# A change to a kernel

A Trainium2 kernel in raw Bass. Each change is traced through the code before it is run; then its result is given, and at the end why.

## The inputs

From the reference program:

~~~python
kernel_name = 'mk_adj_resnorm_d2_adj_r2_b4ab22'
_drawn_inputs = setup_inputs
def setup_inputs(seed: int=0):
    np.random.seed(seed)
    _w = jnp.asarray
    def _rec_inputs():
        import jax
        import jax.numpy as jnp
        _gk = jax.random.key(seed)
        x = -0.0002928 + 1 * jax.random.normal(jax.random.fold_in(_gk, 1), (8, 1024, 128), jnp.float32)
        _w = (1.0 + jnp.arange(1024, dtype=jnp.float32)) ** (-0.5)
        _w = _w / _w.mean()
        _pij = jnp.clip(0.00390625 * _w[:, None] * _w[None, :], 0.0, 1.0)
        _a = jax.random.uniform(jax.random.fold_in(_gk, 2), (1024, 1024)) < _pij
        adj = _a.astype(jnp.int32)
        return (x, adj)
    x, adj = _rec_inputs()
    def _L0_gnn_setup():
        import jax, jax.numpy as jnp
        import numpy as np
        NEG_BIG = -9000000000000000.0
        key = jax.random.key(seed)
        k1, k2, k3, k4 = jax.random.split(key, 4)
        bs, N, Fin, Fout = (8, 1024, 128, 128)
        x = jax.random.normal(k1, (bs, N, Fin), dtype=jnp.float32)
        adj = jax.random.randint(k2, (N, N), 0, 2, dtype=jnp.int32)
        W = jax.random.normal(k3, (Fin, Fout), dtype=jnp.float32) * (1.414 / np.sqrt(Fin))
        a = jax.random.normal(k4, (2 * Fout, 1), dtype=jnp.float32) * 0.1
        return {'x': x, 'adj': adj, 'W': W, 'a': a}
    _L0_gnn_all = _L0_gnn_setup()
    _L0_gnn_in = {k: v for k, v in _L0_gnn_all.items() if k in ('W', 'a')}
    del _L0_gnn_all
    def _L1_gnn_setup():
        import jax, jax.numpy as jnp
        import numpy as np
        ALPHA = 0.2
        EPS = 1e-06
        key = jax.random.key(seed)
        ks = jax.random.split(key, 8)
        B, N, D, H = (2, 1024, 128, 8)
        dh = D // H
        x = jax.random.normal(ks[0], (B, N, D), dtype=jnp.float32)
        adj = jax.random.randint(ks[1], (N, N), 0, 2, dtype=jnp.int32)
        adj = jnp.maximum(adj, jnp.eye(N, dtype=jnp.int32))
        p = jax.random.uniform(ks[2], (B, N, N), dtype=jnp.float32)
        prior = p / jnp.sum(p, axis=-1, keepdims=True)
        W = jax.random.normal(ks[3], (H, D, dh), dtype=jnp.float32) * (1.0 / np.sqrt(D))
        a_src = jax.random.normal(ks[4], (H, dh), dtype=jnp.float32) * (1.0 / np.sqrt(dh))
        a_dst = jax.random.normal(ks[5], (H, dh), dtype=jnp.float32) * (1.0 / np.sqrt(dh))
        beta_tilde = jnp.ones((), dtype=jnp.float32)
        W_out = jax.random.normal(ks[6], (D, D), dtype=jnp.float32) * (1.0 / np.sqrt(D))
        return {'x': x, 'adj': adj, 'prior': prior, 'W': W, 'a_src': a_src, 'a_dst': a_dst, 'beta_tilde': beta_tilde, 'W_out': W_out}
    _L1_gnn_all = _L1_gnn_setup()
    _L1_gnn_in = {k: v for k, v in _L1_gnn_all.items() if k in ('W', 'a_src', 'a_dst', 'beta_tilde', 'W_out')}
    del _L1_gnn_all
    return {'x': x, 'adj': adj, 'L0_gnn_W': _L0_gnn_in['W'], 'L0_gnn_a': _L0_gnn_in['a'], 'L1_gnn_W': _L1_gnn_in['W'], 'L1_gnn_a_src': _L1_gnn_in['a_src'], 'L1_gnn_a_dst': _L1_gnn_in['a_dst'], 'L1_gnn_beta_tilde': _L1_gnn_in['beta_tilde'], 'L1_gnn_W_out': _L1_gnn_in['W_out']}
def setup_inputs(seed=0):
    import zlib
    import numpy as np
    out = dict(_drawn_inputs(seed))
    spreads = {}
    factors = {}
    for name, (base, spread) in spreads.items():
        noise = np.random.default_rng([zlib.crc32(name.encode()), seed]).standard_normal(out[name].shape)
        drawn = base * np.exp(spread * noise) if base else spread * noise
        out[name] = jnp.asarray(drawn.astype(out[name].dtype))
    for name, factor in factors.items():
        out[name] = (out[name] * factor).astype(out[name].dtype)
    return out
~~~

## The kernel

This version passes the check below. Parts that the changes do not touch are left out, as marked.

~~~python
import concourse.bass as bass
from concourse import mybir
from contextlib import ExitStack
F32 = mybir.dt.float32
BF16 = mybir.dt.bfloat16
U8 = mybir.dt.uint8
FP8 = mybir.dt.float8e4
I32 = mybir.dt.int32
ALU = mybir.AluOpType
ACT = mybir.ActivationFunctionType
AX = mybir.AxisListType
RMAX = bass.bass_isa.ReduceOp.max
P = 128
BS, N, D, H = 8, 1024, 128, 8
NT = N // P
DH = D // H
NH = BS * H
KW = DH + 1
VW = 2 * KW
SLOPE = 0.2
LN_EPS = 1e-5
LOG_EPS = 1e-6
STEEP = 2.0 ** 60
EDGE_SHIFT = 5
EDGE_BYTE = 1 << EDGE_SHIFT
EDGE = 0.125
AC = (5, 7, 5, 5, 5, 7, 5, 6)
NC = 4
ACT_X1T, ACT_PROJ = 2, 5
DVE_NORM, DVE_PROJ = 2, 5
DVE_FINISH1, DVE_NORM1 = 5, 7
PE_X1T = 3
class Links:
    def __init__(self, eng, sem, per):
        self.eng, self.sem, self.per = eng, sem, per
    def begin(self, b):
        self.b, self.k = b, 0
    def link(self, ins):
        self.k += 1
        ins.then_inc(self.sem, 1)
        self.eng.wait_ge(self.sem, self.b * self.per + self.k)
    def end(self):
        assert self.k == self.per, (self.k, self.per)
def gnn_kernel(nc, x, adj, w0, a0, w1, a_src, a_dst, beta, w_out, out):
    ctx = ExitStack()
    with ctx:
        def sb(name, shape, dt=F32, where=ctx):
            return where.enter_context(nc.sbuf_tensor(name, shape, dt))
        def sem(name):
            return ctx.enter_context(nc.semaphore(name))
        x1_dram = nc.dram_tensor("x1_scratch", (BS, N, D), F32, kind="Internal").ap()
        es_dram = nc.dram_tensor("es_scratch", (NH, N), F32, kind="Internal").ap()
# ... lines 53 to 59 left out
        Wa1 = sb("Wa1", [P, P])
        W1 = sb("W1", [P, D + 2 * H])
        WoT = sb("WoT", [P, D])
        xp = sb("xp", [P, NT, BS * D])
        edes = sb("edes", [P, NT, 2, NH])
        csum3 = sb("csum3", [P, NH, VW, 3], BF16)
        csr = sb("csr", [1, D])
        crow0 = [sb(f"crow0{q}", [P, 3, D + 1], BF16) for q in range(2)]
        BD = sb("BD", [P, NT, NH, 2])
        R1 = sb("R1", [P, NT, NH])
        cmps = sb("cmps", [P, NH, 2, NT])
        cmph = [sb(f"cmph{q}", [P, 2, NT]) for q in range(4)]
        edp = sb("edp", [P, NT, NH])
        esm = sb("esm", [P, NT, NH])
        Dexp = sb("Dexp", [P, NT, NH])
        m64 = sb("m64", [P, NH])
        M64 = sb("M64", [P, NH])
        lp = sb("lp", [P, 1])
        tiny = sb("tiny", [P, 8])
        stats = sb("stats", [P, NT, 6])
# ... lines 80 to 82 left out
        lneps = sb("lneps", [P, NT])
# ... lines 84 to 86 left out
        idle = sb("idle", [P, 1])
        idle_v = sb("idle_v", [P, 1])
        L0 = ExitStack()
        Pt = [sb(f"Pt{q}", [P, NT, N], F32, L0) for q in range(2)]
        xin = [sb(f"xin{q}", [P, NT, D], F32, L0) for q in range(2)]
        xres0 = [sb(f"xres0{q}", [P, NT, D], F32, L0) for q in range(2)]
        hA = [sb(f"hA{q}", [P, NT, D + 1], F32, L0) for q in range(2)]
        x1b = sb("x1b", [P, NT, D], F32, L0)
        xT = sb("xT", [P, N], F32, L0)
        Rb = sb("Rb", [P, N], F32, L0)
        hp = [sb(f"hp{q}", [P, NT, D], F32, L0) for q in range(2)]
        et = sb("et", [P, NT, D], F32, L0)
        es_row = sb("es_row", [H, N], F32, L0)
        csx = [sb(f"csx_{q}", [P, 1], F32, L0) for q in range(2)]
# ... lines 101 to 116 left out
        C = [sb(f"C{q}", [P, NT, N], U8) for q in range(2)]
        srow = [sb(f"srow{q}", [P, N]) for q in range(4)]
        Hm = [sb(f"Hm{q}", [P, NT, N], FP8) for q in range(2)]
        V = [sb(f"V{q}", [P, NT, VW, 3]) for q in range(4)]
        sb("pad", [P, (2 * N * NT - 4 * 3 * VW * NT * 4) // 4])
        C += [sb(f"C{q}", [P, NT, N], U8) for q in range(2, NC)]
        xres = sb("xres", [P, NT, D])
        hT = sb("hT", [P, N])
        Sb = sb("Sb", [P, NT, H, VW])
        hc = sb("hc", [P, NT, D])
        yout = sb("yout", [P, NT, D])
        XT = ctx.enter_context(nc.psum_tensor("XT", [P, 1024], F32))
        HH = ctx.enter_context(nc.psum_tensor("HH", [P, 3, 512], F32))
        OUT = ctx.enter_context(nc.psum_tensor("OUT", [P, 3, 512], F32))
        cs0_ps = HH[0:1, 2, 258:386]
        cs1_ps = HH[0:1, 2, 300:428]
        acc = [HH[:, 0:2, :], OUT[:, 0:2, :]]
        TP = XT
        OPb = [HH[:, 2, :], OUT[:, 2, :]]
        def third(t, w):
            return [(t[:, 0:2, 0:3 * w].rearrange("p k (t w) -> p k t w", w=w), 0, 6),
                    (t[:, 2, 0:2 * w].rearrange("p (t w) -> p t w", w=w), 6, 8)]
        adj_ld = [sem(f"adj_ld{s}") for s in range(4)]
        w_ld, const_ok = sem("w_ld"), sem("const_ok")
        gi_ok, gT_ps, gt_ok, gtn_ok = sem("gi_ok"), sem("gT_ps"), sem("gt_ok"), sem("gtn_ok")
        deg_ps, empty_ok = sem("deg_ps"), sem("empty_ok")
        wT_ps, wT_ok, wa_ps, w_ok = sem("wT_ps"), sem("wT_ok"), sem("wa_ps"), sem("w_ok")
# ... lines 144 to 149 left out
        relu_ok, P_ok, out_ps, out_rd, min_ok, elu_ok = [sem(n) for n in
            ("relu_ok", "P_ok", "out_ps", "out_rd", "min_ok", "elu_ok")]
        rs_ok, rs1_ok = sem("rs_ok"), sem("rs1_ok")
        mv_ok, x1_ok, x1_st, x1T_ps, x1T_ok = [sem(n) for n in
            ("mv_ok", "x1_ok", "x1_st", "x1T_ps", "x1T_ok")]
        xp_ps, xp_ok, ed_ok, es_ps, es_ok, es_st = [sem(n) for n in
            ("xp_ps", "xp_ok", "ed_ok", "es_ps", "es_ok", "es_st")]
        f_lnk, m_lnk, n_lnk, p_lnk, pf_lnk, pm_lnk = [sem(n) for n in
            ("f_lnk", "m_lnk", "n_lnk", "p_lnk", "pf_lnk", "pm_lnk")]
        pad_ok, cmp_ok = sem("pad_ok"), sem("cmp_ok")
        ed_mx, ed_gmx, edp_ok, bexp_ok, head_ok, z_lnk = [sem(n) for n in
            ("ed_mx", "ed_gmx", "edp_ok", "bexp_ok", "head_ok", "z_lnk")]
        srow_ld = [sem(f"srow_ld{q}") for q in range(4)]
        V_ok, v_lnk, ccmp_a, ccmp_v, hm_ok, hd_ps, red_ok = [sem(n) for n in
            ("V_ok", "v_lnk", "ccmp_a", "ccmp_v", "hm_ok", "hd_ps", "red_ok")]
        hc_ok, hT_ps, hT_ok, op_ps, op_rd, y_ok, y_st, xres_ld = [sem(n) for n in
            ("hc_ok", "hT_ps", "hT_ok", "op_ps", "op_rd", "y_ok", "y_st", "xres_ld")]
        k_lnk, t_lnk, mv1_ok, pt_lnk = [sem(n) for n in ("k_lnk", "t_lnk", "mv1_ok", "pt_lnk")]
        x_t = x.rearrange("b (t p) d -> b p t d", p=P)
        x1_t = x1_dram.rearrange("b (t p) d -> b p t d", p=P)
        out_t = out.rearrange("b (t p) d -> b p t d", p=P)
        adj_t = adj.rearrange("(t p) j -> t p j", p=P)
        N_W = 8
        def l0_steps(eng, body):
            body(0, 0, 0)
            body(1, 1, 0)
            with eng.Fori(0, (BS - 4) // 2) as t:
                body(t * 2 + 2, 0, t + 1)
                body(t * 2 + 3, 1, t + 1)
            body(BS - 2, 0, BS // 2 - 1)
            body(BS - 1, 1, BS // 2 - 1)
        def is_first(b):
            return isinstance(b, int) and b == 0
        def before(b, n):
            return isinstance(b, int) and b < n
        def is_last(b):
            return isinstance(b, int) and b == BS - 1
        block = ctx.enter_context(nc.Block())
        @block.sync
        def _(sp):
# ... lines 190 to 213 left out
            def store_es(b):
                sp.wait_ge(es_ok, b + 1)
                sp.dma_start(es_dram[bass.ds(b * H, H), :], es_row[:]).then_inc(es_st, 16)
            def store_x1(b):
                sp.wait_ge(x1_ok, b + 1)
                sp.dma_start(x1_t[bass.ds(b, 1)].rearrange("o p t d -> (o p) t d")
                             if not isinstance(b, int) else x1_t[b], x1b[:]).then_inc(x1_st, 16)
            def step(b, q):
                if not (isinstance(b, int) and b >= BS - 2):
                    load_in(b, q)
                if not before(b, 2):
                    store_es(b - 2)
                if not is_first(b):
                    store_x1(b - 1)
                    if not is_last(b):
                        load_res(b - 1, 1 - q)
# ... lines 230 to 232 left out
                step(t * 2 + 2, 0)
                step(t * 2 + 3, 1)
            step(BS - 2, 0)
            step(BS - 1, 1)
            sp.wait_ge(es_st, 16)
            sp.wait_ge(cmp_ok, 1)
            sp.wait_ge(out_ps, BS - 1)
            def load_row(b, h):
                n = b * H + h
                if not (isinstance(b, int) and n < 4):
                    sp.wait_ge(ccmp_a, n - 3)
                    sp.wait_ge(ccmp_v, n - 3)
                sp.dma_start(srow[h % 4][:], es_dram[bass.ds(n, 1), :].rearrange("o n -> (o n)")
                             .partition_broadcast(P)).then_inc(srow_ld[h % 4], 16)
                sp.dma_start(cmph[h % 4][:].rearrange("p k t -> p (k t)"),
                             cmps[:, bass.ds(n, 1), :, :].rearrange("p o k t -> p (o k t)")).then_inc(srow_ld[h % 4], 16)
            for h in range(4):
                load_row(0, h)
            store_es(6)
            store_x1(7)
            store_es(7)
            for h in range(4, H):
                load_row(0, h)
            sp.wait_ge(es_st, 16 * BS)
            with sp.Fori(1, BS) as b:
                for h in range(H):
                    load_row(b, h)
        @block.gpsimd
        def _(pool):
            pool.memset(ident[:], 0.0).then_inc(set_lnk, 1)
            pool.wait_ge(set_lnk, 1)
# ... lines 264 to 275 left out
            for q in range(2):
                pool.memset(crow0[q][0:1, 0, D:D + 1], float(N))
                pool.memset(hA[q][:, :, D:D + 1], 1.0)
            pool.memset(emptyb[:], 0.0).then_inc(pad_ok, 1)
            pf = Links(pool, pf_lnk, 1)
            pm = Links(pool, pm_lnk, 1)
            def front(b):
                pf.begin(b)
                pool.wait_ge(mx_ok, b + 1)
                if not is_first(b):
                    pool.wait_ge(R_ok, b)
                pool.tensor_tensor(idle[:], lneps[:, 0:1], lneps[:, 0:1], ALU.add)
                pf.link(pool.partition_all_reduce(smax[:, 1:2], smax[:, 0:1], P, RMAX))
                pool.tensor_tensor(smax[:, 2:3], smax[:, 1:2], rslope[:], ALU.mult).then_inc(gmx_ok, 1)
                pf.end()
            def rsqrt(links, b, ready, done):
                links.begin(b)
                pool.wait_ge(ready, b + 1)
                links.link(pool.tensor_tensor(rstd_e[:], mv[:, :, 1], lneps[:], ALU.add))
                pool.tensor_tensor(rstd[:], rstd_e[:], mhalf[:], ALU.pow).then_inc(done, 1)
                links.end()
            front(0)
            pool.memset(csum3[:], 0.0).then_inc(set_lnk, 1)
            pool.wait_ge(set_lnk, 5)
            pool.memset(csum3[0:1, :, VW - 1, 0], float(N)).then_inc(pad_ok, 1)
            def step(b, q, _):
                if not is_last(b):
                    front(b + 1)
                if not is_first(b):
                    rsqrt(pm, b - 1, mv_ok, rs_ok)
            l0_steps(pool, step)
            rsqrt(pm, BS - 1, mv_ok, rs_ok)
            pool.wait_ge(ed_mx, 1)
            pool.partition_all_reduce(M64[:], m64[:], P, RMAX).then_inc(ed_gmx, 1)
            pool.wait_ge(head_ok, 1)
            vl = Links(pool, v_lnk, 2)
            def values(b, h):
                n = b * H + h
                vl.begin(n)
                if not (isinstance(b, int) and n < 4):
                    pool.wait_ge(hd_ps, n - 3)
                v = V[h % 4]
                bdn = BD[:, :, bass.ds(n, 1), :].rearrange("p t o k -> p t (o k)")
                f0 = bass.ds(b * D + h * DH, DH)
                vk = v[:, :, :, 0].rearrange("p t (k f) -> p t k f", k=2)
                for k in range(2):
                    pool.tensor_tensor(vk[:, :, k, 0:DH], xp[:, :, f0],
                                       bdn[:, :, k:k + 1].to_broadcast([P, NT, DH]), ALU.mult)
                vl.link(pool.tensor_copy(vk[:, :, :, DH:KW].rearrange("p t k o -> p t (k o)"), bdn))
                hi = v[:].bitcast(BF16).rearrange("p t f (k u) -> p (t f) k u", u=2)[:, :, :, 1]
                w = v[:].rearrange("p t f k -> p (t f) k")
                vl.link(pool.tensor_tensor(w[:, :, 1], w[:, :, 0], hi[:, :, 0], ALU.subtract))
                pool.tensor_tensor(w[:, :, 2], w[:, :, 1], hi[:, :, 1], ALU.subtract).then_inc(V_ok, 1)
                vl.end()
            pt = Links(pool, pt_lnk, 1)
            def l1_batch(b):
                for h in range(H):
                    values(b, h)
                    if h == H - 1 and not is_first(b):
                        rsqrt(pt, b - 1, mv1_ok, rs1_ok)
            l1_batch(0)
            with pool.Fori(1, BS) as b:
# ... lines 338 to 340 left out
        def _(act):
# ... lines 342 to 352 left out
            def negate_mask(t0, t1):
                a.activation(GtN[:, t0:t1, :], Gt[:, t0:t1, :], ACT.Copy, scale=-1.0, saturate=False)\
                 .then_inc(gtn_ok, 1)
            bdl = Links(act, bd_lnk, 3)
            def copy_xT(b, q):
                act.wait_ge(xT_ps, b + 1)
                a.activation(xT[:], XT[:], ACT.Copy, accum_out=csx[q][:]).then_inc(xT_ok, 1)
# ... lines 360 to 377 left out
            def scores(b, q, between):
                act.wait_ge(R_ok, b + 1)
                if not (isinstance(b, int) and b < 2):
                    act.wait_ge(out_ps, b - 1)
                for c in range(NT):
                    a.activation(Pt[q][:, c, :], Rb[:], ACT.Relu, scale=bd[q][:, c:c + 1],
                                 bias=bd[q][:, 2 * NT + c:2 * NT + c + 1]).then_inc(relu_ok, 1)
                    if between and c in between:
                        between[c]()
            def copy_x1T(b):
                act.wait_ge(x1T_ps, b + 1)
                a.activation(xT[:], XT[:], ACT.Copy, accum_out=csx1[:]).then_inc(x1T_ok, 1)
            def copy_proj(b):
                act.wait_ge(ed_ok, b + 1)
                for v, t0, t1 in third(HH, D + 2 * H):
                    o = xp[:, t0:t1, bass.ds(b * D, D)]
                    last = a.activation(o if t0 else o.rearrange("p (k t) d -> p k t d", k=2),
                                        v[..., 0:D], ACT.Copy)
                last.then_inc(xp_ok, 1)
                act.wait_ge(es_ps, b + 1)
                if not is_first(b):
                    act.wait_ge(es_st, b * 16)
                a.activation(es_row[:], XT[0:H, :], ACT.Copy).then_inc(es_ok, 1)
            def elu(b):
                act.wait_ge(min_ok, b + 1)
                a.activation(et[:], et[:], ACT.Exp).then_inc(elu_ok, 1)
            def step(b, q, _):
                if not is_last(b):
                    front(b + 1, 1 - q)
                between = {}
                if not before(b, 2):
                    between[ACT_X1T] = lambda: copy_x1T(b - 2)
                    between[ACT_PROJ] = lambda: copy_proj(b - 2)
                if is_last(b):
                    elu(b - 1)
                    for c in sorted(between):
                        between[c]()
                else:
                    scores(b + 1, 1 - q, between)
                if not (isinstance(b, int) and b >= BS - 2):
                    copy_xT(b + 2, q)
            copy_xT(0, 0)
            front(0, 0)
            scores(0, 0, None)
            copy_xT(1, 1)
            act.wait_ge(gt_ok, NT)
            act.wait_ge(w_ok, 1)
            act.wait_ge(gT_ps, NT)
            l0_steps(act, step)
            def compare(b, h):
                n = b * H + h
                act.wait_ge(srow_ld[h % 4], (b * 2 + h // 4 + 1) * 32)
                if not (isinstance(b, int) and n < NC):
                    act.wait_ge(hm_ok, n - NC + 1)
                for c in range(AC[h]):
                    last = a.activation(C[h % NC][:, c, :], srow[h % 4][:], ACT.Sigmoid, scale=STEEP,
                                        bias=cmph[h % 4][:, 0, c:c + 1])
                last.then_inc(ccmp_a, 1)
            for k in range(2):
                compare(0, k)
                negate_mask(k * 4, k * 4 + 4)
            copy_x1T(BS - 2)
            copy_proj(BS - 2)
            elu(BS - 1)
            copy_x1T(BS - 1)
            copy_proj(BS - 1)
            act.wait_ge(edp_ok, 1)
            a.activation(BD[:, :, :, 0], edp[:], ACT.Exp, bias=lp[:])
            a.activation(Dexp[:], edp[:], ACT.Exp, scale=SLOPE, bias=lp[:])
            a.activation(R1[:], esm[:], ACT.Exp, scale=1.0 - SLOPE).then_inc(bexp_ok, 1)
            def copy_hT(b):
                act.wait_ge(hT_ps, b + 1)
                a.activation(hT[:], TP[:], ACT.Copy).then_inc(hT_ok, 1)
            def store_y(b):
                act.wait_ge(y_ok, b + 1)
                act.dma_start(out_t[b] if isinstance(b, int) else
                              out_t[bass.ds(b, 1)].rearrange("o p t d -> (o p) t d"), yout[:]).then_inc(y_st, 16)
            def load_res(b):
                act.dma_start(xres[:], x1_t[b] if isinstance(b, int) else
                              x1_t[bass.ds(b, 1)].rearrange("o p t d -> (o p) t d")).then_inc(xres_ld, 16)
            def l1_batch(b):
                for h in range(2 if is_first(b) else 0, H):
                    compare(b, h)
                    if h == 3 and not is_first(b):
                        if not before(b, 2):
                            store_y(b - 2)
                        load_res(b - 1)
                    if h == 5 and not is_first(b):
                        copy_hT(b - 1)
# ... lines 467 to 477 left out
        def _(dve):
# ... lines 479 to 543 left out
            def scores(b, q, between):
                for c in range(NT):
                    if between and c in between:
                        between[c]()
                    dve.wait_ge(relu_ok, b * NT + c + 1)
                    v.scalar_tensor_tensor(Pt[q][:, c, :], Pt[q][:, c, :], bd[q][:, NT + c:NT + c + 1],
                                           Gt[:, c, :].bitcast(U8), ALU.add, ALU.mult).then_inc(P_ok, 1)
# ... lines 551 to 579 left out
            def finish(b, q, half):
                nl.begin(b)
                dve.wait_ge(xr0_ld[q], (half + 1) * 16)
                nl.link(v.scalar_tensor_tensor(hp[q][:], hp[q][:], 0.0, xres0[q][:], ALU.max, ALU.add))
                dve.wait_ge(elu_ok, b + 1)
                nl.link(v.scalar_tensor_tensor(hp[q][:], et[:], -1.0, hp[q][:], ALU.add, ALU.add))
                layernorm_stats(nl, hp[q], mv_ok)
                nl.end()
# ... lines 588 to 592 left out
            def normalise(b, q):
                dve.wait_ge(rs_ok, b + 1)
                if not is_first(b):
                    dve.wait_ge(x1_st, b * 16)
                    dve.wait_ge(x1T_ps, b)
                layernorm_scale(x1b, hp[q]).then_inc(x1_ok, 1)
            def proj(b):
# ... lines 600 to 609 left out
                three_parts(pl, cs1_ps.rearrange("o (h f) -> o h f", h=H),
                            csr[:].rearrange("o (h f) -> o h f", h=H), *c3).then_inc(ed_ok, 1)
                edn = edes[:, :, 0, bass.ds(b * H, H)].rearrange("p t e -> p e t")
                v.tensor_scalar(cmps[:, bass.ds(b * H, H), 0, :], edn, STEEP, None, ALU.mult)
                v.tensor_scalar(cmps[:, bass.ds(b * H, H), 1, :], edn, -1.0, None, ALU.mult).then_inc(cmp_ok, 1)
                pl.end()
            def step(b, q, half):
                if not is_last(b):
                    front(b + 1, 1 - q)
                if not is_first(b):
                    finish(b - 1, 1 - q, half + q - 1)
                between = {}
                if not before(b, 2):
                    between[DVE_PROJ] = lambda: proj(b - 2)
                if not is_first(b):
                    between[DVE_NORM] = lambda: normalise(b - 1, 1 - q)
                if is_last(b):
                    for c in sorted(between, reverse=True):
                        between[c]()
                    compare(0, 0)
                    compare(0, 1)
                else:
                    scores(b + 1, 1 - q, between)
                divide(b, q)
            def compare(b, h):
                n = b * H + h
                dve.wait_ge(srow_ld[h % 4], (b * 2 + h // 4 + 1) * 32)
                if not (isinstance(b, int) and n < NC):
                    dve.wait_ge(hm_ok, n - NC + 1)
                for c in range(AC[h], NT):
                    last = v.tensor_scalar(C[h % NC][:, c, :], srow[h % 4][:], cmph[h % 4][:, 1, c:c + 1], None,
                                           ALU.is_gt)
                last.then_inc(ccmp_v, 1)
            front(0, 0)
            mask_all()
            dve.wait_ge(gt_ok, NT)
            scores(0, 0, {4: empty_rows})
            l0_steps(dve, step)
            proj(BS - 2)
            finish(BS - 1, 1, BS // 2 - 1)
            normalise(BS - 1, 1)
            proj(BS - 1)
            dve.wait_ge(cmp_ok, BS)
            v.tensor_reduce(m64[:], edes[:, :, 0, :].rearrange("p t e -> p e t"), AX.X, ALU.max).then_inc(ed_mx, 1)
            dve.wait_ge(ed_gmx, 1)
            mb = M64[:].unsqueeze(1).to_broadcast([P, NT, NH])
            v.tensor_tensor(edp[:], edes[:, :, 0, :], mb, ALU.subtract)
            v.tensor_tensor(esm[:], edes[:, :, 1, :], mb, ALU.add).then_inc(edp_ok, 1)
            dve.wait_ge(bexp_ok, 1)
            dve.wait_ge(out_ps, BS)
            v.tensor_scalar(BD[:, :, :, 1], Dexp[:], -1.0, None, ALU.mult).then_inc(head_ok, 1)
            kl = Links(dve, k_lnk, 3)
            tl = Links(dve, t_lnk, 1)
            def mask(b, h):
                n = b * H + h
                dve.wait_ge(ccmp_a, n + 1)
                dve.wait_ge(ccmp_v, n + 1)
                if not (isinstance(b, int) and n < 2):
                    dve.wait_ge(hd_ps, n - 1)
                v.scalar_tensor_tensor(Hm[h % 2][:].rearrange("p t n -> p (t n)").bitcast(I32),
                                       C[h % NC][:].rearrange("p t n -> p (t n)").bitcast(I32), EDGE_SHIFT,
                                       Gt[:].rearrange("p t n -> p (t n)").bitcast(I32),
                                       ALU.logical_shift_left, ALU.bitwise_and).then_inc(hm_ok, 1)
            def parts(b, h):
                n = b * H + h
                dve.wait_ge(hd_ps, n + 1)
                if h == 0 and not is_first(b):
                    dve.wait_ge(hc_ok, b)
                v.tensor_reduce(Sb[:, :, h, :].rearrange("p (k t) c -> p k t c", k=2),
                                acc[h % 2][:, :, 0:4 * VW * 3].rearrange("p k (t c s) -> p k t c s", s=3, c=VW),
                                AX.X, ALU.add).then_inc(red_ok, 1)
# ... lines 681 to 709 left out
            def l1_batch(b):
                for h in range(1, H + 1):
# ... lines 712 to 718 left out
                    elif not is_first(b):
                        parts(b - 1, H - 1)
                    mask(bb, hh)
                    if not is_first(b):
                        if h == 1:
                            combine(b - 1)
                        if h == DVE_FINISH1:
                            finish1(b - 1)
                        if h == DVE_NORM1:
                            normalise1(b - 1)
            mask(0, 0)
            dve.wait_ge(x1_st, 16 * BS)
            l1_batch(0)
            with dve.Fori(1, BS - 1) as b:
                l1_batch(b)
# ... lines 734 to 740 left out
        def _(pe):
# ... lines 742 to 806 left out
                              xT[:, k * 512:(k + 1) * 512], start=True, stop=True)
                last.then_inc(es_ps, 1)
            def step(b, q, half):
                if not is_last(b):
                    front(b + 1, 1 - q)
                products(b, q, 0, PE_X1T)
                if not before(b, 2):
# ... lines 814 to 839 left out
            pe.wait_ge(empty_ok, 1)
            transpose_x(1, 1, 0)
            l0_steps(pe, step)
            for b in (BS - 2, BS - 1):
                transpose_x1(b, BS)
                proj(b)
            pe.wait_ge(head_ok, 1)
            pe.wait_ge(es_ok, BS)
            pe.wait_ge(xp_ok, BS)
            pe.wait_ge(out_rd, BS)
            pe.wait_ge(gtn_ok, 2)
            def head(b, h):
# ... lines 852 to 881 left out
                last.then_inc(op_ps, 1)
            def l1_batch(b):
                for h in range(1, H):
                    head(b, h)
                    if not is_first(b):
                        if h == 1:
                            transposes(b - 1)
                        if h == 3:
# ... lines 890 to 899 left out
_INS = ['x', 'adj', 'L0_gnn_W', 'L0_gnn_a', 'L1_gnn_W', 'L1_gnn_a_src', 'L1_gnn_a_dst', 'L1_gnn_beta_tilde',
        'L1_gnn_W_out']
def kernel(**inputs):
# ... lines 903 to 908 left out
    for name in _INS:
# ... lines 910 to 913 left out
        args.append(nc.dram_tensor(f"in_{name}_dram", a.shape, _mybir.dt.from_np(a.dtype), kind="ExternalInput").ap())
    out = nc.dram_tensor("out_0_dram", (BS, N, D), F32, kind="ExternalOutput").ap()
# ... lines 916 to 919 left out
~~~

## The check

Each version is built for the chip and then run in the instruction-level simulator with its race detector on. The run must end, and the outputs must be finite and agree with the reference within bounds. A version can fail by a data race, a semaphore race, a deadlock, NaN or inf, wrong values, a read of memory that it has not written, or a refusal by the build. The simulator fills memory that was never written with NaN and refuses most reads of bytes that still belong to an earlier tile.

## Change 1, to the kernel above

~~~diff
--- before.py
+++ after.py
@@ -28,7 +28,9 @@
 NC = 4
 ACT_X1T, ACT_PROJ = 2, 5
 DVE_NORM, DVE_PROJ = 2, 5
+T_FINISH, T_TABLES, T_X1T = 2, 3, 4
 DVE_FINISH1, DVE_NORM1 = 5, 7
+PE_LAST = 5
 PE_X1T = 3
 class Links:
     def __init__(self, eng, sem, per):
@@ -60,7 +62,7 @@
         Wa1 = sb("Wa1", [P, P])
         W1 = sb("W1", [P, D + 2 * H])
         WoT = sb("WoT", [P, D])
-        xp = sb("xp", [P, NT, BS * D])
+        xp = sb("xp", [P, NT, NH, KW])
         edes = sb("edes", [P, NT, 2, NH])
         csum3 = sb("csum3", [P, NH, VW, 3], BF16)
         csr = sb("csr", [1, D])
@@ -69,11 +71,11 @@
         R1 = sb("R1", [P, NT, NH])
         cmps = sb("cmps", [P, NH, 2, NT])
         cmph = [sb(f"cmph{q}", [P, 2, NT]) for q in range(4)]
-        edp = sb("edp", [P, NT, NH])
-        esm = sb("esm", [P, NT, NH])
-        Dexp = sb("Dexp", [P, NT, NH])
-        m64 = sb("m64", [P, NH])
-        M64 = sb("M64", [P, NH])
+        edp = sb("edp", [P, NT, H])
+        esm = sb("esm", [P, NT, H])
+        Dexp = sb("Dexp", [P, NT, H])
+        m8 = sb("m8", [P, H])
+        M8 = sb("M8", [P, H])
         lp = sb("lp", [P, 1])
         tiny = sb("tiny", [P, 8])
         stats = sb("stats", [P, NT, 6])
@@ -89,12 +91,14 @@
         L0 = ExitStack()
         Pt = [sb(f"Pt{q}", [P, NT, N], F32, L0) for q in range(2)]
         xin = [sb(f"xin{q}", [P, NT, D], F32, L0) for q in range(2)]
-        xres0 = [sb(f"xres0{q}", [P, NT, D], F32, L0) for q in range(2)]
+        Rb = sb("Rb", [P, N], F32, L0)
         hA = [sb(f"hA{q}", [P, NT, D + 1], F32, L0) for q in range(2)]
+        xres0 = [sb("xres00", [P, NT, D], F32, L0)]
+        hp = [sb("hp0", [P, NT, D], F32, L0)]
+        xres0 += [sb("xres01", [P, NT, D], F32, L0)]
+        hp += [sb("hp1", [P, NT, D], F32, L0)]
         x1b = sb("x1b", [P, NT, D], F32, L0)
         xT = sb("xT", [P, N], F32, L0)
-        Rb = sb("Rb", [P, N], F32, L0)
-        hp = [sb(f"hp{q}", [P, NT, D], F32, L0) for q in range(2)]
         et = sb("et", [P, NT, D], F32, L0)
         es_row = sb("es_row", [H, N], F32, L0)
         csx = [sb(f"csx_{q}", [P, 1], F32, L0) for q in range(2)]
@@ -117,12 +121,11 @@
         C = [sb(f"C{q}", [P, NT, N], U8) for q in range(2)]
         srow = [sb(f"srow{q}", [P, N]) for q in range(4)]
         Hm = [sb(f"Hm{q}", [P, NT, N], FP8) for q in range(2)]
+        C += [sb(f"C{q}", [P, NT, N], U8) for q in range(2, NC)]
         V = [sb(f"V{q}", [P, NT, VW, 3]) for q in range(4)]
-        sb("pad", [P, (2 * N * NT - 4 * 3 * VW * NT * 4) // 4])
-        C += [sb(f"C{q}", [P, NT, N], U8) for q in range(2, NC)]
+        Sb = sb("Sb", [P, NT, H, VW])
         xres = sb("xres", [P, NT, D])
         hT = sb("hT", [P, N])
-        Sb = sb("Sb", [P, NT, H, VW])
         hc = sb("hc", [P, NT, D])
         yout = sb("yout", [P, NT, D])
         XT = ctx.enter_context(nc.psum_tensor("XT", [P, 1024], F32))
@@ -130,7 +133,7 @@
         OUT = ctx.enter_context(nc.psum_tensor("OUT", [P, 3, 512], F32))
         cs0_ps = HH[0:1, 2, 258:386]
         cs1_ps = HH[0:1, 2, 300:428]
-        acc = [HH[:, 0:2, :], OUT[:, 0:2, :]]
+        acc = [OUT[:, 0:2, :], HH[:, 0:2, :]]
         TP = XT
         OPb = [HH[:, 2, :], OUT[:, 2, :]]
         def third(t, w):
@@ -157,9 +160,10 @@
         f_lnk, m_lnk, n_lnk, p_lnk, pf_lnk, pm_lnk = [sem(n) for n in
             ("f_lnk", "m_lnk", "n_lnk", "p_lnk", "pf_lnk", "pm_lnk")]
         pad_ok, cmp_ok = sem("pad_ok"), sem("cmp_ok")
-        ed_mx, ed_gmx, edp_ok, bexp_ok, head_ok, z_lnk = [sem(n) for n in
-            ("ed_mx", "ed_gmx", "edp_ok", "bexp_ok", "head_ok", "z_lnk")]
+        ed_mx, ed_gmx, edp_ok, d_lnk, bexp_ok, z_lnk = [sem(n) for n in
+            ("ed_mx", "ed_gmx", "edp_ok", "d_lnk", "bexp_ok", "z_lnk")]
         srow_ld = [sem(f"srow_ld{q}") for q in range(4)]
+        vm_ok = sem("vm_ok")
         V_ok, v_lnk, ccmp_a, ccmp_v, hm_ok, hd_ps, red_ok = [sem(n) for n in
             ("V_ok", "v_lnk", "ccmp_a", "ccmp_v", "hm_ok", "hd_ps", "red_ok")]
         hc_ok, hT_ps, hT_ok, op_ps, op_rd, y_ok, y_st, xres_ld = [sem(n) for n in
@@ -233,10 +237,6 @@
                 step(t * 2 + 2, 0)
                 step(t * 2 + 3, 1)
             step(BS - 2, 0)
-            step(BS - 1, 1)
-            sp.wait_ge(es_st, 16)
-            sp.wait_ge(cmp_ok, 1)
-            sp.wait_ge(out_ps, BS - 1)
             def load_row(b, h):
                 n = b * H + h
                 if not (isinstance(b, int) and n < 4):
@@ -246,17 +246,23 @@
                              .partition_broadcast(P)).then_inc(srow_ld[h % 4], 16)
                 sp.dma_start(cmph[h % 4][:].rearrange("p k t -> p (k t)"),
                              cmps[:, bass.ds(n, 1), :, :].rearrange("p o k t -> p (o k t)")).then_inc(srow_ld[h % 4], 16)
+            sp.wait_ge(es_st, 16)
+            sp.wait_ge(cmp_ok, 1)
+            sp.wait_ge(out_ps, BS - 1)
             for h in range(4):
                 load_row(0, h)
-            store_es(6)
-            store_x1(7)
-            store_es(7)
+            store_es(BS - 3)
+            store_x1(BS - 2)
+            store_es(BS - 2)
             for h in range(4, H):
                 load_row(0, h)
-            sp.wait_ge(es_st, 16 * BS)
-            with sp.Fori(1, BS) as b:
+            sp.wait_ge(es_st, 16 * (BS - 1))
+            with sp.Fori(1, BS - 1) as b:
                 for h in range(H):
                     load_row(b, h)
+            sp.wait_ge(es_st, 16 * BS)
+            for h in range(H):
+                load_row(BS - 1, h)
         @block.gpsimd
         def _(pool):
             pool.memset(ident[:], 0.0).then_inc(set_lnk, 1)
@@ -276,6 +282,7 @@
             for q in range(2):
                 pool.memset(crow0[q][0:1, 0, D:D + 1], float(N))
                 pool.memset(hA[q][:, :, D:D + 1], 1.0)
+            pool.memset(xp[:, :, :, DH:KW], 1.0)
             pool.memset(emptyb[:], 0.0).then_inc(pad_ok, 1)
             pf = Links(pool, pf_lnk, 1)
             pm = Links(pool, pm_lnk, 1)
@@ -298,30 +305,28 @@
             pool.memset(csum3[:], 0.0).then_inc(set_lnk, 1)
             pool.wait_ge(set_lnk, 5)
             pool.memset(csum3[0:1, :, VW - 1, 0], float(N)).then_inc(pad_ok, 1)
+            def table_max(b):
+                pool.wait_ge(ed_mx, b + 1)
+                if not is_first(b):
+                    pool.wait_ge(edp_ok, b)
+                pool.tensor_tensor(idle[:], lneps[:, 0:1], lneps[:, 0:1], ALU.add)
+                pool.partition_all_reduce(M8[:], m8[:], P, RMAX).then_inc(ed_gmx, 1)
             def step(b, q, _):
                 if not is_last(b):
                     front(b + 1)
+                if is_last(b):
+                    table_max(b - 2)
                 if not is_first(b):
                     rsqrt(pm, b - 1, mv_ok, rs_ok)
+                if not before(b, 2) and not is_last(b):
+                    table_max(b - 2)
             l0_steps(pool, step)
-            rsqrt(pm, BS - 1, mv_ok, rs_ok)
-            pool.wait_ge(ed_mx, 1)
-            pool.partition_all_reduce(M64[:], m64[:], P, RMAX).then_inc(ed_gmx, 1)
-            pool.wait_ge(head_ok, 1)
-            vl = Links(pool, v_lnk, 2)
-            def values(b, h):
+            vl = Links(pool, v_lnk, 1)
+            def split_values(b, h):
                 n = b * H + h
                 vl.begin(n)
-                if not (isinstance(b, int) and n < 4):
-                    pool.wait_ge(hd_ps, n - 3)
+                pool.wait_ge(vm_ok, n + 1)
                 v = V[h % 4]
-                bdn = BD[:, :, bass.ds(n, 1), :].rearrange("p t o k -> p t (o k)")
-                f0 = bass.ds(b * D + h * DH, DH)
-                vk = v[:, :, :, 0].rearrange("p t (k f) -> p t k f", k=2)
-                for k in range(2):
-                    pool.tensor_tensor(vk[:, :, k, 0:DH], xp[:, :, f0],
-                                       bdn[:, :, k:k + 1].to_broadcast([P, NT, DH]), ALU.mult)
-                vl.link(pool.tensor_copy(vk[:, :, :, DH:KW].rearrange("p t k o -> p t (k o)"), bdn))
                 hi = v[:].bitcast(BF16).rearrange("p t f (k u) -> p (t f) k u", u=2)[:, :, :, 1]
                 w = v[:].rearrange("p t f k -> p (t f) k")
                 vl.link(pool.tensor_tensor(w[:, :, 1], w[:, :, 0], hi[:, :, 0], ALU.subtract))
@@ -330,8 +335,15 @@
             pt = Links(pool, pt_lnk, 1)
             def l1_batch(b):
                 for h in range(H):
-                    values(b, h)
-                    if h == H - 1 and not is_first(b):
+                    split_values(b, h)
+                    if is_first(b):
+                        if h == T_FINISH:
+                            rsqrt(pm, BS - 1, mv_ok, rs_ok)
+                        if h == T_TABLES:
+                            table_max(BS - 2)
+                        if h == H - 1:
+                            table_max(BS - 1)
+                    elif h == H - 1:
                         rsqrt(pt, b - 1, mv1_ok, rs1_ok)
             l1_batch(0)
             with pool.Fori(1, BS) as b:
@@ -389,10 +401,11 @@
                 a.activation(xT[:], XT[:], ACT.Copy, accum_out=csx1[:]).then_inc(x1T_ok, 1)
             def copy_proj(b):
                 act.wait_ge(ed_ok, b + 1)
-                for v, t0, t1 in third(HH, D + 2 * H):
-                    o = xp[:, t0:t1, bass.ds(b * D, D)]
-                    last = a.activation(o if t0 else o.rearrange("p (k t) d -> p k t d", k=2),
-                                        v[..., 0:D], ACT.Copy)
+                for t in range(0, NT, 3):
+                    w = min(3, NT - t)
+                    last = a.activation(xp[:, t:t + w, bass.ds(b * H, H), 0:DH],
+                                        HH[:, t // 3, 0:w * (D + 2 * H)].rearrange("p (t w) -> p t w", t=w)[:, :, 0:D]
+                                        .rearrange("p t (h f) -> p t h f", h=H), ACT.Copy)
                 last.then_inc(xp_ok, 1)
                 act.wait_ge(es_ps, b + 1)
                 if not is_first(b):
@@ -401,29 +414,6 @@
             def elu(b):
                 act.wait_ge(min_ok, b + 1)
                 a.activation(et[:], et[:], ACT.Exp).then_inc(elu_ok, 1)
-            def step(b, q, _):
-                if not is_last(b):
-                    front(b + 1, 1 - q)
-                between = {}
-                if not before(b, 2):
-                    between[ACT_X1T] = lambda: copy_x1T(b - 2)
-                    between[ACT_PROJ] = lambda: copy_proj(b - 2)
-                if is_last(b):
-                    elu(b - 1)
-                    for c in sorted(between):
-                        between[c]()
-                else:
-                    scores(b + 1, 1 - q, between)
-                if not (isinstance(b, int) and b >= BS - 2):
-                    copy_xT(b + 2, q)
-            copy_xT(0, 0)
-            front(0, 0)
-            scores(0, 0, None)
-            copy_xT(1, 1)
-            act.wait_ge(gt_ok, NT)
-            act.wait_ge(w_ok, 1)
-            act.wait_ge(gT_ps, NT)
-            l0_steps(act, step)
             def compare(b, h):
                 n = b * H + h
                 act.wait_ge(srow_ld[h % 4], (b * 2 + h // 4 + 1) * 32)
@@ -433,18 +423,47 @@
                     last = a.activation(C[h % NC][:, c, :], srow[h % 4][:], ACT.Sigmoid, scale=STEEP,
                                         bias=cmph[h % 4][:, 0, c:c + 1])
                 last.then_inc(ccmp_a, 1)
-            for k in range(2):
-                compare(0, k)
-                negate_mask(k * 4, k * 4 + 4)
-            copy_x1T(BS - 2)
-            copy_proj(BS - 2)
-            elu(BS - 1)
-            copy_x1T(BS - 1)
-            copy_proj(BS - 1)
-            act.wait_ge(edp_ok, 1)
-            a.activation(BD[:, :, :, 0], edp[:], ACT.Exp, bias=lp[:])
-            a.activation(Dexp[:], edp[:], ACT.Exp, scale=SLOPE, bias=lp[:])
-            a.activation(R1[:], esm[:], ACT.Exp, scale=1.0 - SLOPE).then_inc(bexp_ok, 1)
+            dl = Links(act, d_lnk, 1)
+            def tables(b):
+                dl.begin(b)
+                act.wait_ge(edp_ok, b + 1)
+                bh = bass.ds(b * H, H)
+                dl.link(a.activation(Dexp[:], edp[:], ACT.Exp, scale=SLOPE, bias=lp[:]))
+                a.activation(BD[:, :, bh, 0], edp[:], ACT.Exp, bias=lp[:])
+                a.activation(BD[:, :, bh, 1], Dexp[:], ACT.Copy, scale=-1.0)
+                a.activation(R1[:, :, bh], esm[:], ACT.Exp, scale=1.0 - SLOPE).then_inc(bexp_ok, 1)
+                dl.end()
+            def step(b, q, _):
+                if is_last(b):
+                    copy_x1T(b - 2)
+                    elu(b - 1)
+                    copy_proj(b - 2)
+                    tables(b - 2)
+                    compare(0, 0)
+                    copy_x1T(b - 1)
+                    compare(0, 1)
+                    copy_proj(b - 1)
+                    return
+                front(b + 1, 1 - q)
+                between = {}
+                if not before(b, 2):
+                    between[ACT_X1T] = lambda: copy_x1T(b - 2)
+                    between[ACT_PROJ] = lambda: copy_proj(b - 2)
+                scores(b + 1, 1 - q, between)
+                if before(b, 2):
+                    negate_mask(b * 4, b * 4 + 4)
+                if not (isinstance(b, int) and b >= BS - 2):
+                    copy_xT(b + 2, q)
+                if not before(b, 2):
+                    tables(b - 2)
+            copy_xT(0, 0)
+            front(0, 0)
+            scores(0, 0, None)
+            copy_xT(1, 1)
+            act.wait_ge(gt_ok, NT)
+            act.wait_ge(w_ok, 1)
+            act.wait_ge(gT_ps, NT)
+            l0_steps(act, step)
             def copy_hT(b):
                 act.wait_ge(hT_ps, b + 1)
                 a.activation(hT[:], TP[:], ACT.Copy).then_inc(hT_ok, 1)
@@ -458,6 +477,19 @@
             def l1_batch(b):
                 for h in range(2 if is_first(b) else 0, H):
                     compare(b, h)
+                    if is_first(b):
+                        if h == T_FINISH:
+                            elu(BS - 1)
+                        if h == T_TABLES:
+                            tables(BS - 2)
+                        if h == T_X1T:
+                            copy_x1T(BS - 1)
+                            act.dma_start(x1_t[BS - 1], x1b[:]).then_inc(x1_st, 16)
+                        if h == H - 1:
+                            copy_proj(BS - 1)
+                            act.wait_ge(es_ok, BS)
+                            act.dma_start(es_dram[(BS - 1) * H:BS * H, :], es_row[:]).then_inc(es_st, 16)
+                            tables(BS - 1)
                     if h == 3 and not is_first(b):
                         if not before(b, 2):
                             store_y(b - 2)
@@ -610,12 +642,37 @@
                 three_parts(pl, cs1_ps.rearrange("o (h f) -> o h f", h=H),
                             csr[:].rearrange("o (h f) -> o h f", h=H), *c3).then_inc(ed_ok, 1)
                 edn = edes[:, :, 0, bass.ds(b * H, H)].rearrange("p t e -> p e t")
-                v.tensor_scalar(cmps[:, bass.ds(b * H, H), 0, :], edn, STEEP, None, ALU.mult)
+                if not is_first(b):
+                    dve.wait_ge(ed_gmx, b)
+                v.tensor_copy(idle_v[:], lneps[:, 0:1])
+                v.tensor_reduce(m8[:], edn, AX.X, ALU.max).then_inc(ed_mx, 1)
+                v.tensor_scalar(
+cmps[:, bass.ds(b * H, H), 0, :], edn, STEEP, None, ALU.mult)
                 v.tensor_scalar(cmps[:, bass.ds(b * H, H), 1, :], edn, -1.0, None, ALU.mult).then_inc(cmp_ok, 1)
                 pl.end()
+            def tables(b):
+                dve.wait_ge(ed_gmx, b + 1)
+                if not is_first(b):
+                    dve.wait_ge(bexp_ok, b)
+                bh = bass.ds(b * H, H)
+                mb = M8[:].unsqueeze(1).to_broadcast([P, NT, H])
+                v.tensor_tensor(edp[:], edes[:, :, 0, bh], mb, ALU.subtract)
+                v.tensor_tensor(esm[:], edes[:, :, 1, bh], mb, ALU.add).then_inc(edp_ok, 1)
             def step(b, q, half):
-                if not is_last(b):
-                    front(b + 1, 1 - q)
+                if is_last(b):
+                    finish(b - 1, 1 - q, half + q - 1)
+                    proj(b - 2)
+                    normalise(b - 1, 1 - q)
+                    tables(b - 2)
+                    compare(0, 0)
+                    compare(0, 1)
+                    values(0, 0)
+                    values(0, 1)
+                    proj(b - 1)
+                    mask(0, 0)
+                    divide(b, q)
+                    return
+                front(b + 1, 1 - q)
                 if not is_first(b):
                     finish(b - 1, 1 - q, half + q - 1)
                 between = {}
@@ -623,13 +680,9 @@
                     between[DVE_PROJ] = lambda: proj(b - 2)
                 if not is_first(b):
                     between[DVE_NORM] = lambda: normalise(b - 1, 1 - q)
-                if is_last(b):
-                    for c in sorted(between, reverse=True):
-                        between[c]()
-                    compare(0, 0)
-                    compare(0, 1)
-                else:
-                    scores(b + 1, 1 - q, between)
+                scores(b + 1, 1 - q, between)
+                if not before(b, 2):
+                    tables(b - 2)
                 divide(b, q)
             def compare(b, h):
                 n = b * H + h
@@ -640,26 +693,20 @@
                     last = v.tensor_scalar(C[h % NC][:, c, :], srow[h % 4][:], cmph[h % 4][:, 1, c:c + 1], None,
                                            ALU.is_gt)
                 last.then_inc(ccmp_v, 1)
-            front(0, 0)
-            mask_all()
-            dve.wait_ge(gt_ok, NT)
-            scores(0, 0, {4: empty_rows})
-            l0_steps(dve, step)
-            proj(BS - 2)
-            finish(BS - 1, 1, BS // 2 - 1)
-            normalise(BS - 1, 1)
-            proj(BS - 1)
-            dve.wait_ge(cmp_ok, BS)
-            v.tensor_reduce(m64[:], edes[:, :, 0, :].rearrange("p t e -> p e t"), AX.X, ALU.max).then_inc(ed_mx, 1)
-            dve.wait_ge(ed_gmx, 1)
-            mb = M64[:].unsqueeze(1).to_broadcast([P, NT, NH])
-            v.tensor_tensor(edp[:], edes[:, :, 0, :], mb, ALU.subtract)
-            v.tensor_tensor(esm[:], edes[:, :, 1, :], mb, ALU.add).then_inc(edp_ok, 1)
-            dve.wait_ge(bexp_ok, 1)
-            dve.wait_ge(out_ps, BS)
-            v.tensor_scalar(BD[:, :, :, 1], Dexp[:], -1.0, None, ALU.mult).then_inc(head_ok, 1)
-            kl = Links(dve, k_lnk, 3)
-            tl = Links(dve, t_lnk, 1)
+            def values(b, h):
+                n = b * H + h
+                if is_first(b) and h == 0:
+                    dve.wait_ge(xp_ok, 1)
+                    dve.wait_ge(bexp_ok, 1)
+                if h == 0 and not is_first(b):
+                    dve.wait_ge(xp_ok, b + 1)
+                    dve.wait_ge(bexp_ok, b + 1)
+                if not (isinstance(b, int) and n < 4):
+                    dve.wait_ge(hd_ps, n - 3)
+                v.tensor_tensor(V[h % 4][:, :, :, 0].rearrange("p t (k f) -> p t k f", k=2),
+                                xp[:, :, bass.ds(n, 1), :].to_broadcast([P, NT, 2, KW]),
+                                BD[:, :, bass.ds(n, 1), :].rearrange("p t o k -> p t (o k)").unsqueeze(3)
+                                .to_broadcast([P, NT, 2, KW]), ALU.mult).then_inc(vm_ok, 1)
             def mask(b, h):
                 n = b * H + h
                 dve.wait_ge(ccmp_a, n + 1)
@@ -670,6 +717,13 @@
                                        C[h % NC][:].rearrange("p t n -> p (t n)").bitcast(I32), EDGE_SHIFT,
                                        Gt[:].rearrange("p t n -> p (t n)").bitcast(I32),
                                        ALU.logical_shift_left, ALU.bitwise_and).then_inc(hm_ok, 1)
+            front(0, 0)
+            mask_all()
+            dve.wait_ge(gt_ok, NT)
+            scores(0, 0, {4: empty_rows})
+            l0_steps(dve, step)
+            kl = Links(dve, k_lnk, 3)
+            tl = Links(dve, t_lnk, 1)
             def parts(b, h):
                 n = b * H + h
                 dve.wait_ge(hd_ps, n + 1)
@@ -719,6 +773,18 @@
                     elif not is_first(b):
                         parts(b - 1, H - 1)
                     mask(bb, hh)
+                    if not (is_last(b) and h + 2 >= H):
+                        values(*((b, h + 2) if h + 2 < H else (b + 1, h + 2 - H)))
+                    if is_first(b):
+                        if h == T_FINISH:
+                            finish(BS - 1, 1, BS // 2 - 1)
+                        if h == T_TABLES:
+                            normalise(BS - 1, 1)
+                            tables(BS - 2)
+                        if h == H - 1:
+                            proj(BS - 1)
+                        if h == H:
+                            tables(BS - 1)
                     if not is_first(b):
                         if h == 1:
                             combine(b - 1)
@@ -726,8 +792,7 @@
                             finish1(b - 1)
                         if h == DVE_NORM1:
                             normalise1(b - 1)
-            mask(0, 0)
-            dve.wait_ge(x1_st, 16 * BS)
+            values(0, 2)
             l1_batch(0)
             with dve.Fori(1, BS - 1) as b:
                 l1_batch(b)
@@ -807,6 +872,16 @@
                               xT[:, k * 512:(k + 1) * 512], start=True, stop=True)
                 last.then_inc(es_ps, 1)
             def step(b, q, half):
+                if is_last(b):
+                    transpose_x1(b - 2, BS)
+                    products(b, q, 0, 1)
+                    proj(b - 2)
+                    products(b, q, 1, PE_LAST)
+                    transpose_x1(b - 1, BS)
+                    products(b, q, PE_LAST, NT - 1)
+                    proj(b - 1)
+                    products(b, q, NT - 1, NT)
+                    return
                 if not is_last(b):
                     front(b + 1, 1 - q)
                 products(b, q, 0, PE_X1T)
@@ -840,12 +915,6 @@
             pe.wait_ge(empty_ok, 1)
             transpose_x(1, 1, 0)
             l0_steps(pe, step)
-            for b in (BS - 2, BS - 1):
-                transpose_x1(b, BS)
-                proj(b)
-            pe.wait_ge(head_ok, 1)
-            pe.wait_ge(es_ok, BS)
-            pe.wait_ge(xp_ok, BS)
             pe.wait_ge(out_rd, BS)
             pe.wait_ge(gtn_ok, 2)
             def head(b, h):
@@ -882,7 +951,19 @@
                 last.then_inc(op_ps, 1)
             def l1_batch(b):
                 for h in range(1, H):
+                    if is_first(b) and h == 1:
+                        pe.wait_ge(ed_ok, BS - 1)
+                        pe.wait_ge(xp_ok, BS - 1)
                     head(b, h)
+                    if is_first(b):
+                        if h == T_X1T:
+                            transpose_x1(BS - 1, BS)
+                        if h == H - 2:
+                            pe.wait_ge(red_ok, H - 2)
+                            proj(BS - 1)
+                            pe.wait_ge(ed_ok, BS)
+                            pe.wait_ge(xp_ok, BS)
+                            pe.wait_ge(es_ok, BS)
                     if not is_first(b):
                         if h == 1:
                             transposes(b - 1)
~~~

### Trace

1. Hunks in order.
- Constants: `T_FINISH, T_TABLES, T_X1T = 2, 3, 4`, `PE_LAST = 5`.
- `xp` becomes [P,8,64,17]. `edp`, `esm`, `Dexp` shrink to [P,8,8], and `m64`/`M64` become `m8`/`M8`.
- L0 buffers are reordered. In L1 `C2`/`C3` move before `V`, `pad` goes, and `Sb` moves. `acc` swaps OUT and HH.
- Semaphores: `head_ok` is replaced by `d_lnk`, and `vm_ok` is new.
- SP: the last step is dropped, `store_es(7)` and `store_x1(7)` go, and the es_st waits are split.
- Pool: ones column of `xp`, `table_max`, `split_values` with one link, and tail work inside `l1_batch(0)`.
- ACT: new `copy_proj` view, `tables`, a last step, and tail work with two DMAs in `l1_batch(0)`.
- DVE: `m8` reduce in `proj`, `tables`, a last step, `values`, and tail work in `l1_batch(0)`. The wait `x1_st, 16 * BS` is removed.
- PE: last step reordered, and batch 7's transpose and projection moved into `l1_batch(0)`.

2. Space. `xp` grows by 8·64·4 = 2048 bytes. The three tables shrink by 3·1792 = 5376 bytes. The total falls, so there is no space question.

3. L0 layout, assuming the printed order from offset 0: Pt0 0–32768, Pt1 to 65536, xin to 73728, Rb to 77824, hA to 86080, xres00 to 90176, hp0 to 94272, xres01 to 98368, hp1 to 102464, x1b to 106560.
L1 layout: C0/C1 to 16384, srow to 32768, Hm0 32768–40960, Hm1 to 49152, C2 to 57344, C3 to 65536, V to 78592, Sb to 87296, xres to 91392, hT to 95488, hc to 99584, yout to 103680.

4. Does the early `mask(0, 0)` overwrite Pt1 under batch 7's products? Hm0 covers chunks 0 and 1. DVE runs `proj(b - 1)` first, and PE issues that projection after `products(b, q, PE_LAST, NT - 1)`. The Trainium skill (TensorE: Matmul & The Clock Gate) states that matmuls complete in program order, so chunks 0–6 have been read. The body of `products` is left out; with one Pt chunk per index this closes.

5. C3 covers chunks 6 and 7. ACT writes it in `compare(0, 3)`, after `elu(BS - 1)` at h = 2, which waits `min_ok` 8. That comes from `divide(7)` (left out), which by its role follows batch 7's products. `compare(0, 2)` touches chunks 4 and 5 only, and follows `copy_proj(6)`. Both close.

6. V0 and V1 lie over xin, whose last input was transposed steps earlier. V2 lies over the end of xin and Rb, V3 over Rb and hA0. Rb's last reader is ACT's scores(7), which DVE followed through `relu_ok`; hA0 belongs to batch 6. V slot reuse is covered by `dve.wait_ge(hd_ps, n - 3)`.

7. New operands. In `copy_proj`, bank t//3 holds tiles 3k..3k+2 (in the last bank only 6 and 7) in up to 3·144 = 432 columns, the same map as `third`. `values` has shape [P,8,2,17] on all three operands, all in SBUF on VectorE. `xp`'s ones column is written by Pool before `pad_ok`. `tables` on ACT waits `edp_ok`, and its Dexp to BD[...,1] dependency is closed by `dl.link`.

8. m8/M8 chain. `proj(b)` waits `ed_gmx` b, `table_max(b)` waits `ed_mx` b+1 and `edp_ok` b, and `tables(b)` waits `ed_gmx` b+1 and `bexp_ok` b. For b = 5 in the last step, DVE does proj(5), normalise(6), tables(5). Pool does table_max(5), then rsqrt(6), whose `mv_ok` 7 comes from finish(6) earlier. No cycle.

9. `l1_batch(0)` by hand, early trips. At h = 2 DVE runs finish(7), which waits `elu_ok` 8, given by ACT after compare(0,2). At h = 3 normalise(7) waits `rs_ok` 8, given by Pool at its h = 2; tables(6) gives `edp_ok` 7, which ACT's tables(6) takes after compare(0,3). At h = 4 ACT's copy_x1T(7) needs PE past head(0,4), which needs mask 4 and so only compare(0,4), already issued. All progress.

10. At h = 6 PE waits `red_ok` 6 after head(0,6). The lines choosing `parts` are partly left out; the `parts(b - 1, H - 1)` branch fits a lag of two, so parts(0,5) comes at h = 7. DVE's proj(7) follows and gives `ed_ok` 8 and `ed_mx` 8. ACT finishes copy_proj(7), waits `es_ok` 8, issues its store, and calls `tables(BS - 1)`.

11. Which increment releases that call? It executes `act.wait_ge(edp_ok, b + 1)`, so edp_ok ≥ 8. DVE's `tables` calls give 5 by step 6 (b = 0..4), 6 in the last step, and 7 at h = 3. The eighth is `if h == H: tables(BS - 1)`, at h = 8. In that trip `mask(bb, hh)` stands before it.

12. What does the mask at h = 8 wait for? The assignment of `bb, hh` is left out. However, `mask(0, 0)` ran in the last step and trips 1..7 mask heads 1..7, so trip 8 is head n = 8, whether written (1,0) or (0,8). It executes `dve.wait_ge(ccmp_a, n + 1)`, so ccmp_a ≥ 9. ACT's increments so far are compare(0,0) and (0,1) in the step and h = 2..7 in `l1_batch(0)`, which is 8. The ninth is compare(1,0), in ACT's `l1_batch(1)`, behind `tables(BS - 1)`.

13. Could a third engine break this? Only ACT's `compare` increments `ccmp_a`, and only DVE's `tables` increments `edp_ok`. ACT's queue stands at edp_ok ≥ 8 with 7 reached. DVE's stands at ccmp_a ≥ 9 with 8 reached. Each needed instruction is later in the other's stream. The older code called the single table stage before `l1_batch`, so the two never crossed. SP, Pool and PE then run dry on ccmp, `vm_ok` and masks.

14. Remaining place: x1b's last store, issued by ACT with `x1_st`. The removed DVE wait leaves no printed wait for 128, and yout overlaps x1b at 102464–103680. The Trainium skill (DMA: Bandwidth & Descriptors) says a shared queue does not order two DMAs. finish1, normalise1 and ACT's end are partly left out, so this race is only possible. It lies in batch 1, past the stall.

15. Ranking: the circular wait between ACT's tables(7) and DVE's mask of head 8 holds on every schedule and is met at the end of batch 0, ahead of the possible x1b race. The forecast is a hang.

Verdict before the run: it deadlocks (chance of passing: 5 in 100).

### Result

The version failed with a data race.

~~~text
RaceCondition: Single-core race (core 0)
WRITE(Hm0) without proper synchronization with prior op READ(Pt1) which is PE instruction #1063, but this WRITE is only synchronized with PE instructions through #1060.
Prior Instruction I-3614 :  PE Matmult out=[dt.float32@OUT_set+1153:[[1536, 128], [1, 129]]] in=[dt.float32@hA1_set:[[1032, 128], [1, 129]], dt.float32@Pt1_set+896:[[8192, 128], [1, 128]]] start_tensor_calc=True stop_tensor_calc=False tile_size=(128, 128) tile_position=(0, 0) 
Current Instruction I-2025 : DVE TensorScalarPtr wait:S[ccmp_v]>=1 out=[dt.int32@Hm0_set:[[2048, 128], [1, 2048]]] in=[dt.int32@C0_set:[[2048, 128], [1, 2048]], 5, dt.int32@Gt_set:[[2048, 128], [1, 2048]]] op0=AluOpType.logical_shift_left reverse0=False op1=AluOpType.bitwise_and reverse1=False apply_transpose=False is_tensor_scalar_addr=False is_scalar_tensor_tensor=True is_tensor_tensor_scan=False negate_second_output=False  update:S[hm_ok]++1
~~~

## Trying a fix

DVE is ordered only through PE #1060; PE #1063 reads `Pt1_set+896`, chunk 0 of output tile 7, into `OUT_set+1153`. So the index of `products` likely counts output tiles, each reading every chunk, and the change leaves tile 7 after `proj(b - 1)`. `mask(0, 0)` (`ccmp_v>=1`) can write Hm0 before it is done. ACT's `compare(0, 2)` can overwrite Pt1 through C2 likewise. Both need `out_ps` 8, waited for in their last steps. One other ordering slip and one possible one are mended. Steps 11 to 13 give ACT's `tables(7)` against the mask of head 8: DVE's `tables(7)` goes ahead of that mask. Step 14 gives batch 7's `x1_st` store: the removed wait for 128 returns after DVE's `l1_batch(0)`, before yout and, likely, the last residual load.

~~~diff
--- before.py
+++ after.py
@@ -444,4 +444,5 @@
                     compare(0, 1)
                     copy_proj(b - 1)
+                    act.wait_ge(out_ps, BS)
                     return
                 front(b + 1, 1 - q)
@@ -670,4 +671,5 @@
                     values(0, 1)
                     proj(b - 1)
+                    dve.wait_ge(out_ps, BS)
                     mask(0, 0)
                     divide(b, q)
@@ -773,4 +775,6 @@
                     elif not is_first(b):
                         parts(b - 1, H - 1)
+                    if is_first(b) and h == H:
+                        tables(BS - 1)
                     mask(bb, hh)
                     if not (is_last(b) and h + 2 >= H):
@@ -784,6 +788,4 @@
                         if h == H - 1:
                             proj(BS - 1)
-                        if h == H:
-                            tables(BS - 1)
                     if not is_first(b):
                         if h == 1:
@@ -795,4 +797,5 @@
             values(0, 2)
             l1_batch(0)
+            dve.wait_ge(x1_st, 16 * BS)
             with dve.Fori(1, BS - 1) as b:
                 l1_batch(b)
~~~

PE reaches `out_ps` 8 without needing the mask or later ACT work, so both new waits can end. DVE's `tables(7)` needs `ed_gmx` 8 and `bexp_ok` 7, both reachable from batch 0 before head 8. ACT issues the store for `x1_st` 128 at h = 4. No buffer or semaphore is added. The left-out bodies of `products`, `proj` and `l1_batch` may still hide an ordering fault, in PSUM above all. Chance of passing: 73 in 100.

The patched version passed the check.

The run confirms that the four changes together pass, though not on a chip. It does not show that each is needed. DVE's wait for `out_ps` removes the reported race. ACT's wait covers the like one at `compare(0, 2)`, which no run reported. `mask(0, 0)` and ACT's later work can no longer overlap the last product tile. That `out_ps` 8 covers that tile rests on the left-out body of `products` and on the pass. Moving `tables(BS - 1)` follows from printed lines, apart from the left-out assignment of `bb, hh`. That the `x1_st` wait is needed rests on left-out ones and is not proven.

## Why change 1 failed

A write to bytes that another engine's earlier instruction reads must be synchronized with that read, as the race message demands. Before the change `dve.wait_ge(out_ps, BS)` stood ahead of the `head_ok` increment, and `mask(0, 0)` came after it. The change deleted that wait with the old block and moved `mask(0, 0)` into the last step, ahead of `divide(b, q)`. The work before it orders DVE after PE's `proj(b - 1)`, but PE issues `products(b, q, NT - 1, NT)` after that projection.

A chip would be exposed too. The engines run in parallel and synchronize only through semaphores, and none ordered this pair. Whether a late tile reads mask bytes depends on timing.

The trace in hindsight. Step 4 went wrong. It looked at the right pair, then closed it with "with one Pt chunk per index this closes", an untested reading of `products`.

The printed code pointed the other way. `OUT` is [P, 3, 512] and has to hold eight tiles of 129 columns, up to three per bank. Taking one chunk per index would leave several accumulation groups open in one bank. The Trainium skill's PSUM page says two such groups cannot both use `first_mm`. Step 1 also never listed the deleted `dve.wait_ge(out_ps, BS)`.

Step 5 repeats the mistake: `compare(0, 2)` following `copy_proj(6)` does not cover tile 7's read of chunks 4 and 5.

The circular wait of steps 11 to 13 holds by the printed code, given that trip 8 masks head 8, as step 12 infers. It lay behind the race, so no run showed it and the forecast named the wrong failure. The patched version lacks it, because DVE's `tables(BS - 1)` now precedes the mask of head 8. The possible `x1b` race of step 14 stays unsettled: the patched version restores the wait, so its pass does not tell whether the race was there.

To carry over. When a change moves a write over an aliased matmul operand ahead of the last product, establish whether the product index counts operand chunks or output tiles. Then check that something still orders the write after the final product, such as a wait on its semaphore, here `out_ps`, and that this wait was not deleted with the old block.
